# A change to a kernel

A Trainium2 kernel in raw Bass. Each change is traced through the code before it is run; then its result is given, and at the end why.

## The inputs

From the reference program:

~~~python
kernel_name = 'mk_lm_tower_d1_tok_ids768_r4_3e7bb3'
~~~

The reference program's inputs, by name, type and shape:

~~~text
x: int32 [64, 128]
fside_BSS_adj_cooc: float32 [64, 128, 128]
itok_BS_1_30519: int32 [64, 128]
fside_BSS_adj_het: float32 [64, 128, 128]
itok_BS_0_30521: int32 [64, 128]
fside_BSS_adj_isg: float32 [64, 128, 128]
itok_BS_1_30520: int32 [64, 128]
L0_tok_word_emb: float32 [30522, 192]
L0_tok_pos_emb: float32 [128, 192]
L0_tok_W_cooc: float32 [16, 192]
L0_tok_b_cooc: float32 [16]
L0_tok_W_het: float32 [16, 192]
L0_tok_b_het: float32 [16]
L0_tok_W_isg: float32 [16, 192]
L0_tok_b_isg: float32 [16]
L0_tok_W_proj: float32 [192, 240]
L0_tok_b_proj: float32 [192]
L0_tok_ln_gamma: float32 [192]
L0_tok_ln_beta: float32 [192]
L0_attn_w1: float32 [16, 3]
L0_attn_b1: float32 [16]
L0_attn_w2: float32 [16, 16]
L0_attn_b2: float32 [16]
L0_attn_w3: float32 [192, 16]
L0_attn_b3: float32 [192]
L0_attn_freq: float32 [16]
L0_attn_deltas_abs: float32 [192]
L0_attn_bias: float32 [192]
L0_ffn_Wr: float32 [8, 192]
L0_ffn_Wi: float32 [8, 768, 192]
L0_ffn_bi: float32 [8, 768]
L0_ffn_Wo: float32 [8, 192, 768]
L0_ffn_bo: float32 [8, 192]
~~~

## The kernel

This version passes the check below. Parts that the changes do not touch are left out, as marked.

~~~python
from contextlib import ExitStack
import concourse.bass as bass
from concourse import mybir
B, S, D = 64, 128, 192
V = 30522
GRAPHS, GD = 3, 16
E, F = 8, 768
D0 = 128
D1 = D - D0
PG = D1 + GRAPHS * GD
Q = 4
NQ = B // Q
FC = F // 128
WI, WO = 2 * F, FC * D
WE = WI + WO
UP, DOWN = WI + FC, WO + D
BLOB = UP + DOWN
XROW = 2 * D + 4
TS = 256
NT = (2 * B * S + E * (TS - 1)) // TS
NC = NT * TS // 128
CC = 8
NCH = D // CC
RING = 4
KG = GRAPHS * Q
QG = 4
GRP = QG * Q
NG = NQ // QG
XR = D // D1
HC = D // 2
PIECES = ((0, 8), (8, 24), (32, 32))
GROUPS = ((0, 32), (32, 32))
HALF = B // 2
W3 = 3
WB = 2
ROUNDS = -(-NT // WB)
FIRST = 3
AHEAD = 5
RX = 6
RY = 4
TG = 16
TB = B // TG
PICKS = 2 * TB
ID_0 = float((127 + 7 - B) * S)
NFFT = 2 * S
EPS_TOK, EPS_LN = 1e-12, 1e-5
TWO_PI = 6.283185307179586
# ... lines 48 to 50 left out
MAGIC = 12582912.0
SPARE = 2 * TS
LATE = 8
def tower(nc, t, out):
    fp32, bf16, i32, u32 = mybir.dt.float32, mybir.dt.bfloat16, mybir.dt.int32, mybir.dt.uint32
    ALU, ACT, AX = mybir.AluOpType, mybir.ActivationFunctionType, mybir.AxisListType
    ctx = ExitStack()
    with ctx:
        def sb(name, shape, dt=fp32):
            return ctx.enter_context(nc.sbuf_tensor(name, shape, dt))
        def sem(name):
            return ctx.enter_context(nc.semaphore(name))
        def repeat(ap, at, n):
            dims = [list(d) for d in ap.ap]
            dims.insert(at, [0, n])
            return bass.AP(tensor=ap.tensor, offset=ap.offset, ap=dims)
        def reverse(ap):
            dims = [list(d) for d in ap.ap]
            step, n = dims[-1]
            dims[-1] = [-step, n]
            return bass.AP(tensor=ap.tensor, offset=ap.offset + step * (n - 1), ap=dims)
        def after(eng, semaphore, value):
            if not isinstance(value, int) or value > 0:
                eng.wait_ge(semaphore, value)
        def steps(eng, n, body, first=1, last=0):
            for it in range(first):
                body(it)
            with eng.Fori(first, n - last) as it:
                body(it)
            for it in range(n - last, n):
                body(it)
        out_rows = out[0:B * S, :].rearrange("(b s) d -> b s d", s=S)
        kpad_d = nc.dram_tensor("kpad_d", (D, NFFT), fp32).ap()
        xtab_d = nc.dram_tensor("xtab_d", (B * S, XROW // 2), fp32).ap()
        blob_d = nc.dram_tensor("blob_d", (E, 128, BLOB), fp32).ap()
        def parts(room):
            up_w, down_w = room[:, 0:UP], room[:, UP:BLOB]
            return (up_w[:, 0:WI // 2].bitcast(bf16), up_w[:, WI // 2:WI].bitcast(bf16), up_w[:, WI:UP],
                    down_w[:, 0:WO // 2].bitcast(bf16), down_w[:, WO // 2:WO].bitcast(bf16), down_w[:, WO:DOWN])
        ident = sb("ident", [128, 128])
        identb = sb("identb", [128, 128], bf16)
        tri = sb("tri", [128, 128], bf16)
        ones_b = sb("ones_b", [128, 128], bf16)
        zero_f = sb("zero_f", [128, 2, D])
        iota_f = sb("iota_f", [128, 256])
        iota_r = sb("iota_r", [128, NC, 2], bf16)
        cst = sb("cst", [128, 128 + 128 + 256 + 128 + 1 + NC + 2 * TG])
        powers = cst[:, 641 + NC:641 + NC + 2 * TG].rearrange("p (k g) -> p k g", k=2)
        mean_w = sb("mean_w", [128, Q])
        cs = sb("cs", [128, 2, KG])
        ids_i = sb("ids_i", [128, 1 + GRAPHS, B], i32)
        wp0 = sb("wp0", [128, D])
        wp1 = sb("wp1", [PG, D])
        posb = sb("posb", [128, D])
        scale_shift = sb("scale_shift", [128, 2 * D])
        gamma, beta = scale_shift[:, 0:D], scale_shift[:, D:2 * D]
        wg = sb("wg", [128, 2, GRAPHS, 128])
        gbias = sb("gbias", [128, 1])
        wr = sb("wr", [128, XR, 128])
        onesf = sb("onesf", [128, E])
        junk = sb("junk", [128, 1])
        filt = sb("filt", [128, 2, 4])
        net = sb("net", [16, 16 + D + 3 + 16 + S])
        w2T, w3T, net_cols = net[:, 0:16], net[:, 16:16 + D], net[:, 16 + D:19 + D]
        w1T, net_z = net[0:3, 19 + D:35 + D], net[0:3, 35 + D:35 + D + S]
        kT = sb("kT", [128, 2, NFFT])
        emb_g = sb("emb_g", [128, 2, Q, D])
        ev_g = sb("ev_g", [128, 2, GRAPHS, Q, D])
        adj_s = sb("adj_s", [128, 2, GRAPHS, Q, 128])
        gt_s = sb("gt_s", [128, 2, KG])
        xt0 = sb("xt0", [128, 2, Q * 128])
        xt1 = sb("xt1", [128, 2, Q * 128])
        ys = sb("ys", [128, 2, Q, D])
        stats = sb("stats", [128, GRP, 6])
        mv = sb("mv", [128, GRP, 2])
        rs = sb("rs", [128, 3, HALF])
        ln1 = sb("ln1", [128, Q])
        ln2 = sb("ln2", [128, 2, 2, Q])
        ln3 = sb("ln3", [128, 2, B])
        Hs = sb("Hs", [128, B, D])
        start = Hs[:, B - 8:B, :].rearrange("p b d -> p (b d)")
        share_w = Hs[:, B - 9, 0:128]
        pos, bproj = start[:, 0:D], start[:, D:2 * D]
        posT0, posT1 = start[:, 2 * D:2 * D + 128], start[0:D1, 2 * D + 128:2 * D + 256]
        dec = start[:, 2 * D + 256:2 * D + 512].rearrange("p (c t) -> p c t", c=2)
        sinb = start[0:16, 2 * D + 512:2 * D + 1152].rearrange("p (n t) -> p n t", n=5)
        U_room = sb("U", [128, max(D * B, B * XROW // 2)])
        U = U_room[:, 0:D * B]
        Ut = U.rearrange("p (c b) -> p c b", b=B)
# ... lines 140 to 151 left out
        wsm = sb("wsm", [128, 4, B])
        rt = ev_g[:, :, :, :, :].rearrange("p a g q d -> p (a g q d)")
        toep = rt[:, 0:RING * CC * 128].rearrange("p (a c t) -> p a c t", a=RING, c=CC)
        at = [0]
        def carve(n):
            at[0] += n
            assert at[0] <= 2 * GRAPHS * Q * D
            return rt[:, at[0] - n:at[0]]
        oh = carve(2 * E * B).rearrange("p (k b e) -> p k b e", k=2, e=E)
# ... lines 161 to 163 left out
        def of_group(room, g):
            first, n = GROUPS[g]
            return room[:, E * first:E * (first + n)].rearrange("p (e b) -> p e b", e=E)
        cnt = carve(4 * E).rearrange("p (a e) -> p a e", a=4)
        slot = carve(2 * B)
# ... lines 169 to 186 left out
        def sums(i):
            return bank[5 + i // 2][:, (i % 2) * NC:(i % 2 + 1) * NC]
# ... lines 189 to 191 left out
        def carve_h(n):
            at_h[0] += n
            assert at_h[0] <= D * B
            return flat[:, at_h[0] - n:at_h[0]]
# ... lines 196 to 203 left out
        bank = [ctx.enter_context(nc.psum_tensor(f"bank{i}", [128, 512], fp32)) for i in range(8)]
# ... lines 205 to 209 left out
        filt_arg = sem("filt_arg")
        kpad_stored = sem("kpad_stored")
        kready = sem("kready")
        dec_done = sem("dec_done")
        pos_done = sem("pos_done")
        pos_t = sem("pos_t")
        pos_ts = sem("pos_ts")
        adj_in = [sem(f"adj_in{p}") for p in range(2)]
        emb_in = [sem(f"emb_in{p}") for p in range(2)]
        ev_in = [[sem(f"ev_in{p}{j}") for j in range(GRAPHS)] for p in range(2)]
        pool_turn = sem("pool_turn")
        sp_turn = sem("sp_turn")
        summed = sem("summed")
        colsum = sem("colsum")
        cs_ready = sem("cs_ready")
        emb_t = sem("emb_t")
        xt_ready = sem("xt_ready")
        gvec = sem("gvec")
        gt_ready = sem("gt_ready")
        gfeat = sem("gfeat")
        gfeat_ready = sem("gfeat_ready")
        proj = sem("proj")
        proj_read = sem("proj_read")
        ln_ready = sem("ln_ready")
        rows_done = sem("rows_done")
        moments_done = sem("moments_done")
        w_in = sem("w_in")
        w_hi = sem("w_hi")
        w_lo = sem("w_lo")
        w_out = sem("w_out")
        toep_in = [sem(f"toep_in{s}") for s in range(RING)]
        turned = sem("turned")
        conv = sem("conv")
        conv_read = sem("conv_read")
        rest_done = sem("rest_done")
        ln_done = sem("ln_done")
        xrow_out = sem("xrow_out")
# ... lines 247 to 284 left out
        N_LOADS = 17
        def landed_by(q):
            return 16 * (q // 2 + 1)
        def store_expert(eng, e):
            eng.wait_ge(w_lo, e + 1)
            eng.dma_start(blob_d[bass.ds(e, 1), :, :].rearrange("e p x -> p (e x)"), blob[:, :]).then_inc(w_out, 16)
        @block.sync
        def _(sp):
            n = [0]
            def load(dst, src):
                n[0] += 1
                sp.dma_start(dst, src).then_inc(loaded, 16)
            sp.dma_start(ids_i[:, :, :], t["ids"].rearrange("p (j b) -> p j b", j=1 + GRAPHS)).then_inc(ids_in, 16)
            load(cst[:, :], t["cst"])
            load(wp0[:, :], t["WpT"][0:D0, :])
            load(wp1[:, :], t["WpT"][D0:D0 + PG, :])
            load(pos[:, :], t["pos"])
            load(bproj[:, :], t["b_proj"].partition_broadcast(128))
            load(scale_shift[:, :], t["gamma_beta"].partition_broadcast(128))
            pitch = 2 * GRAPHS * 128
            for c, first, rows in ((0, 0, D0), (1, 128 - D1, D1)):
                own = bass.AP(tensor=wg, offset=first * pitch + c * GRAPHS * 128 + D1,
                              ap=[[pitch, rows], [128 + GD, GRAPHS], [1, GD]])
                load(own, t["WgT"][c * D0:c * D0 + rows, :].rearrange("d (j g) -> d j g", j=GRAPHS))
            load(gbias[D1:PG, :], t["gbias"])
            for h in range(2):
                e = slice(h * E, (h + 1) * E)
                load(wr[:, h, e], t["WrT"][0:D0, :])
                load(wr[h * D1:(h + 1) * D1, 2, e], t["WrT"][D0:D, :])
            load(filt[:, 0, 0:3], t["filt"][0:D0, :])
            load(filt[0:D1, 1, 0:3], t["filt"][D0:D, :])
            load(net[:, 0:19 + D], t["net"])
            load(net[0:3, 19 + D:35 + D + S], t["net_in"])
            assert n[0] == N_LOADS, n[0]
            def load_adj(i, p):
                for j in range(GRAPHS):
                    sp.dma_start(adj_s[:, p, j, :, :].rearrange("p r h -> p (r h)"),
                                 t["adj"][j][bass.ds(i * Q, Q), :, :].rearrange("b (c r) h -> (b c) (r h)", r=Q)).then_inc(adj_in[p], 16)
            def load_expert(e):
                sp.dma_start(wst[:, :], t["wsrc"][bass.ds(e, 1), :, :].rearrange("e p x -> p (e x)")).then_inc(w_in, 16)
                bi, bo = parts(blob)[2], parts(blob)[5]
                sp.dma_start(bi, t["bi"][bass.ds(e, 1), :, :].rearrange("e p x -> p (e x)")).then_inc(w_in, 16)
                sp.dma_start(bo,
                              t["bo"][bass.ds(e, 1), :, :].rearrange("e o x -> o (e x)").to_broadcast([128, D])).then_inc(w_in, 16)
            load_adj(0, 0)
            load_adj(1, 1)
            load_expert(0)
            with sp.Fori(0, NQ // 2 - 1) as it:
                for p in range(2):
                    sp.wait_ge(colsum, 2 * it + p + 1)
                    load_adj(2 * it + p + 2, p)
                sp.wait_ge(w_out, 16 * (it + 1))
                sp.sem_inc(sp_turn, 1)
                load_expert(it + 1)
            sp.wait_ge(kready, 2)
            sp.dma_start(kpad_d[0:D0, :], kT[:, 0, :]).then_inc(kpad_stored, 16)
            sp.dma_start(kpad_d[D0:D, :], kT[0:D1, 1, :]).then_inc(kpad_stored, 16)
            sp.wait_ge(kpad_stored, 32)
            def load_toep(c, s):
                src = bass.AP(tensor=kpad_d.tensor, offset=c * (CC * NFFT), ap=[[1, 128], [NFFT, CC], [1, 128]])
                sp.dma_start(toep[:, s, :, :], src).then_inc(toep_in[s], 16)
            sp.wait_ge(gvec, NQ)
            for s in range(RING):
                load_toep(s, s)
            store_expert(sp, E - 1)
            with sp.Fori(1, NCH // RING) as it:
                for s in range(RING):
                    sp.wait_ge(turned, it * RING + s + 1 - RING)
                    load_toep(it * RING + s, s)
            def store_rows(g):
                sp.dma_start(out_rows[bass.ds(g * GRP, GRP), :, :].rearrange("b s d -> s b d"),
                             Hs[:, bass.ds(g * GRP, GRP), :]).then_inc(h_out, 16)
            def store_inputs(g):
                sp.wait_ge(wts_done, g // 2 + 1)
                sp.sem_inc(sp_turn, 1)
                sp.wait_ge(ln_done, QG * (g + 1))
                sp.sem_inc(sp_turn, 1)
                sp.dma_start(xtab_d[bass.ds(g * (GRP * S), GRP * S), :].rearrange("(b s) x -> s b x", s=S),
                             xrow_f[:, bass.ds(g * GRP, GRP), :]).then_inc(xrow_out, 16)
            sp.wait_ge(cast_done, 1)
# ... lines 365 to 374 left out
            def expert(q):
                return sp.value_load(eid[0:1, bass.ds(q, 1)], min_val=0, max_val=E - 1)
            def load_up(e, w):
                sp.dma_start(wbuf[w][:, 0:UP], blob_d[bass.ds(e, 1), :, 0:UP].rearrange("e p x -> p (e x)")).then_inc(wi_in[w], 16)
            def load_down(e, w):
                sp.dma_start(wbuf[w][:, UP:BLOB], blob_d[bass.ds(e, 1), :, UP:BLOB].rearrange("e p x -> p (e x)")).then_inc(wo_in[w], 16)
# ... lines 381 to 383 left out
            def reload_up(q, w):
                e, held = expert(q), expert(q - WB)
                sp.wait_ge(gelu, FC // 2 * (q - WB + 1))
                sp.sem_inc(sp_turn, 1)
                with sp.If(e != held):
                    load_up(e, w)
                with sp.Else():
                    sp.sem_inc(wi_in[w], 16)
            def reload_down(q, w):
                e, held = expert(q), expert(q - WB)
                sp.wait_ge(biased, q - WB + 1)
                sp.sem_inc(sp_turn, 1)
                with sp.If(e != held):
                    load_down(e, w)
                with sp.Else():
                    sp.sem_inc(wo_in[w], 16)
            def reload(it):
                for w in range(WB):
                    q = WB * it + w
                    if isinstance(q, int) and q >= NT:
                        break
                    reload_up(q, w)
                    if not (isinstance(q, int) and q == WB):
                        reload_down(q - 1, 1 - w)
            reload(1)
            with sp.Fori(2, ROUNDS - 1) as it:
                reload(it)
            reload(ROUNDS - 1)
            reload_down(NT - 1, (NT - 1) % WB)
            sp.wait_ge(h_out, 16 * (NG + 1))
            for h in range(2):
                for a in range(2):
                    sp.wait_ge(scat[h][a], landed_by(NT - 1 - (NT - 1 - a) % 2))
        @block.gpsimd
        def _(pool):
            def gathers(i):
                p = i % 2
                if i > 0:
                    pool.wait_ge(ev_in[1 - p][0], 16 * Q * ((i - 1) // 2 + 1))
                after(pool, emb_t, i - 1)
                for b in range(Q):
                    pool.indirect_dma_start(emb_g[:, p, b, :], None, t["word_emb"],
                                            bass.IndirectOffsetOnAxis(ap=ids_i[:, 0, i * Q + b:i * Q + b + 1], axis=0)).then_inc(emb_in[p], 16)
                after(pool, gvec, i - 1)
                for j in range(GRAPHS):
                    if j == 2:
                        pool.wait_ge(emb_in[p], 16 * Q * (i // 2 + 1))
                    elif i > 0:
                        pool.wait_ge(ev_in[1 - p][j + 1], 16 * Q * ((i - 1) // 2 + 1))
                    for b in range(Q):
                        pool.indirect_dma_start(ev_g[:, p, j, b, :], None, t["word_emb"],
                                                bass.IndirectOffsetOnAxis(ap=ids_i[:, 1 + j, i * Q + b:i * Q + b + 1], axis=0)).then_inc(ev_in[p][j], 16)
            pool.wait_ge(ids_in, 16)
            for i in range(NQ):
                gathers(i)
            for c in range(D0 // CC, NCH):
                k = c * CC - D0
                pool.wait_ge(conv_read, c + 1)
                nc.gpsimd.tensor_copy(rest_h[:, :, k:k + CC], Hs[:, :, c * CC:(c + 1) * CC]).then_inc(rest_done, 1)
            def fetch(q):
                after(pool, hid, q - RX + 1)
                for h in range(2):
                    pool.indirect_dma_start(xg_f[:, q % RX, h, :], None, xtab_d,
                                            bass.IndirectOffsetOnAxis(ap=id_g[:, 2 * q + h:2 * q + h + 1], axis=0)).then_inc(xg_in[q % RX], 16)
            def add_rows(q):
                before = held[q] if q in held else landed_by(q - 1)
                for h in range(2):
                    if q > 1:
                        pool.wait_ge(scat[h][q % 2], landed_by(q - 2))
                    if q > 0:
                        pool.wait_ge(scat[h][(q - 1) % 2], before)
                        pool.sem_inc(pool_turn, 1)
                pool.wait_ge(yo_ready, q + 1)
                for h in range(2):
                    pool.indirect_dma_start(out, bass.IndirectOffsetOnAxis(ap=id_s[:, 2 * q + h:2 * q + h + 1], axis=0), yo[:, q % RY, h, :], None,
                                            compute_op=ALU.add).then_inc(scat[h][q % 2], 16)
            pool.wait_ge(xrow_out, 16 * NG)
            pool.wait_ge(w_out, 16 * E)
            pool.wait_ge(ids_done, 1)
            for q in range(FIRST):
                fetch(q)
            held = {NT - LATE + k: pool.value_load(late[0:1, k:k + 1], min_val=landed_by(NT - LATE - 3), max_val=landed_by(NT - 2)) for k in range(LATE)}
            pool.wait_ge(h_out, 16 * (NG + 1))
            fetched = FIRST
            for q in range(NT):
                while fetched < min(NT, q + FIRST + 1 + min(q // 2, AHEAD - FIRST)):
                    fetch(fetched)
                    fetched += 1
# ... lines 472 to 476 left out
        def _(pe):
            mm = nc.tensor.matmul
            pe.wait_ge(loaded, 16 * N_LOADS)
            mm(bank[7][0:16, 0:128], w1T, net_z, start=True, stop=True).then_inc(filt_step, 1)
            nc.tensor.transpose(bank[1][:, 0:128], pos[:, 0:D0], cst[:, 0:128])
            nc.tensor.transpose(bank[1][0:D1, 128:256], pos[:, D0:D], cst[:, 0:128]).then_inc(pos_t, 1)
            pe.wait_ge(pos_ts, 1)
            mm(bank[2][:, 0:D], posT0[:, :], wp0[:, :], start=True, stop=False)
            mm(bank[2][:, 0:D], posT1[:, :], wp1[0:D1, :], start=False, stop=True).then_inc(pos_t, 1)
            pe.wait_ge(cast_done, 1)
            for r in range(XR):
# ... lines 488 to 490 left out
            def filter_layer(n):
                pe.wait_ge(filt_in, n)
                if n == 1:
                    mm(bank[7][0:16, 128:256], w2T, sinb[:, 3, :], start=True, stop=True).then_inc(filt_step, 1)
                else:
                    mm(bank[7][:, 256:384], w3T[:, 0:D0], sinb[:, 4, :], start=True, stop=True)
                    mm(bank[7][0:D1, 384:512], w3T[:, D0:D], sinb[:, 4, :], start=True, stop=True).then_inc(filt_step, 1)
                    pe.wait_ge(kready, 2)
            def column_means(i, p):
                pe.wait_ge(summed, i + 1)
                after(pe, cs_ready, i)
                for j in range(GRAPHS):
                    k = p * KG + j * Q
                    last = mm(bank[0][:, k:k + Q], adj_s[:, p, j, 0, :], mean_w[:, :], start=True, stop=True)
                last.then_inc(colsum, 1)
            def turn_embeddings(it, i, p):
                after(pe, xt_ready, i)
                pe.wait_ge(emb_in[p], 16 * Q * (it + 1))
                for b in range(Q):
                    nc.tensor.transpose(bank[1][:, b * 128:(b + 1) * 128], emb_g[:, p, b, 0:D0], ident[:, :])
                    last = nc.tensor.transpose(bank[2][0:D1, b * 128:(b + 1) * 128], emb_g[:, p, b, D0:D], ident[:, :])
                last.then_inc(emb_t, 1)
            def graph_vectors(it, i, p):
                pe.wait_ge(cs_ready, i + 1)
                after(pe, gfeat_ready, i)
                for j in range(GRAPHS):
                    pe.wait_ge(ev_in[p][j], 16 * Q * (it + 1))
                    for b in range(Q):
                        k = j * Q + b
                        mm(bank[3][:, k:k + 1], ev_g[:, p, j, b, 0:D0], cs[:, p, k:k + 1], start=True, stop=True)
                        last = mm(bank[3][:, 16 + k:17 + k], ev_g[:, p, j, b, D - 128:D], cs[:, p, k:k + 1], start=True, stop=True)
                last.then_inc(gvec, 1)
            def graph_features(i):
                pe.wait_ge(gt_ready, i + 1)
                for j in range(GRAPHS):
                    for c in range(2):
                        last = mm(bank[3][:, 256:256 + Q], wg[:, c, j, :], gt_s[:, c, j * Q:(j + 1) * Q],
                                  start=j == 0 and c == 0, stop=j == GRAPHS - 1 and c == 1)
                last.then_inc(gfeat, 1)
            def project(i, p):
                after(pe, proj_read, i - 1)
                pe.wait_ge(gfeat_ready, i + 1)
                for b in range(Q):
                    ps = bank[4 + 2 * p + b // 2][:, (b % 2) * D:(b % 2 + 1) * D]
                    mm(ps, xt0[:, p, b * 128:(b + 1) * 128], wp0[:, :], start=True, stop=False)
                    last = mm(ps, xt1[0:PG, p, b * 128:(b + 1) * 128], wp1[:, :], start=False, stop=True)
                last.then_inc(proj, 1)
            def pair(it):
                for p in range(2):
                    i = 2 * it + p
                    opening = isinstance(it, int) and it == 0
                    turn_embeddings(it, i, p)
                    if not (isinstance(i, int) and i == NQ - 1):
                        column_means(i + 1, 1 - p)
                    graph_vectors(it, i, p)
                    graph_features(i)
                    if opening and p == 1:
                        filter_layer(2)
                    project(i, p)
                    if opening and p == 0:
                        filter_layer(1)
            column_means(0, 0)
            steps(pe, NQ // 2, pair, last=1)
            pe.wait_ge(rows_done, NQ)
            def chunk(it, s):
                c = it * RING + s
                pe.wait_ge(turned, c + 1)
                for k in range(CC):
                    n = 2 if k < CC - 1 else 1
                    last = mm(bank[6 + s % 2][:, k * B:(k + n) * B], tp[:, s % 2, k, :],
                              Ut[:, bass.ds(c * CC + k, n), :].rearrange("p c b -> p (c b)"), start=True, stop=True)
                last.then_inc(conv, 1)
            for s in range(RING):
                if s >= 2:
# ... lines 565 to 570 left out
            def turn_quad(i):
                if i == 0:
                    pe.wait_ge(conv_read, NCH)
                after(pe, xnT_ready, i - 1)
                to = (bank[1], bank[2]) if i % 2 == 0 else (bank[5], bank[6])
                for h in range(Q // 2):
                    b = i * Q + 2 * h
                    if i == 0 and h == 0:
                        pe.wait_ge(rest_done, NCH - D0 // CC)
                    for c, part in enumerate((Hs[:, b, 0:D0], Hs[:, b + 1, 0:D0], rest_h[:, b:b + 2, :].rearrange("p b d -> p (b d)"))):
                        c += XR * h
                        last = nc.tensor.transpose(to[c // 4][:, c % 4 * 128:c % 4 * 128 + 128], part, ident[:, :])
                last.then_inc(xn_t, 1)
            def score(i):
                p = i % 2
                g = next(k for k, (first, n) in enumerate(GROUPS) if i * Q < first + n)
                pe.wait_ge(xnT_ready, i + 1)
                after(pe, chosen, g - 1)
                for h in range(Q // 2):
                    at_h = (i * Q - GROUPS[g][0] + 2 * h) * E
                    for r in range(XR):
                        last = mm(bank[3 + g % 2][:, at_h:at_h + 128], xnT[:, p, XR * h + r, :], wr[:, r, :], start=r == 0, stop=r == XR - 1)
                last.then_inc(logits, 1)
            def rank(g):
                pe.wait_ge(hot_ready, g + 1)
                first, n = GROUPS[g]
                place = bank[7][:, E * first:E * (first + n)]
                by_row = lambda ap: ap.rearrange("p e b -> p b e")
                mm(place, tri[:, :], by_row(of_group(ohb, g)), start=True, stop=False)
                last = mm(place, ones_b[:, :], by_row(of_group(cum, g)), start=False, stop=g == 0)
                for k in range(g):
                    ends = of_group(cum, k)[:, :, GROUPS[k][1] - 1]
                    last = mm(place, ones_b[:, :], repeat(ends, 1, n), start=False, stop=k == g - 1)
                last = mm(bank[0][:, 0:E], ones_b[:, :], of_group(cum, g)[:, :, n - 1], start=g == 0, stop=g == len(GROUPS) - 1)
                last.then_inc(ranks, 1)
            pe.wait_ge(router_ready, 1)
            turn_quad(0)
            for i in range(NQ):
                if i + 1 < NQ:
                    turn_quad(i + 1)
                score(i)
# ... lines 612 to 617 left out
            for x in (5, 6):
                mm(bank[x][:, 0:2 * NC], zero_b, ramp, start=True, stop=False)
            for g in range(TG):
                pe.wait_ge(hot_p_ready, g + 1)
# ... lines 622 to 628 left out
            def idle_passes(n):
                for _ in range(n):
                    mm(bank[2][:, 0:128], zero_b, identb[:, :], start=True, stop=True)
            idle_passes(45)
            pe.wait_ge(ids_done, 1)
            idle_passes(40)
            xT_ps = bank[0][:, :].bitcast(bf16)
            def turn_rows(q):
                pe.wait_ge(x_lo, q + 1)
                for h in range(2):
                    for c in range(3):
                        last = nc.tensor.transpose(xT_ps[:, c * TS + h * 128:c * TS + h * 128 + 128],
                                                   xs[:, q % 2, h, c * 128:(c + 1) * 128], identb[:, :])
                last.then_inc(xg_t, 1)
            def up_tile(q):
# ... lines 644 to 648 left out
                for f in range(FC):
                    if f % 2 == 0:
                        after(pe, gelu, FC // 2 * (q - 1) + f // 2 + 1)
                    ps = bank[2 + f // 2][:, (f % 2) * TS:(f % 2 + 1) * TS]
                    a = slice(f * 128, (f + 1) * 128)
                    r = slice(F + f * 128, F + (f + 1) * 128)
                    mm(ps, hi[:, a], x0, start=True, stop=False)
                    mm(ps, hi[:, a], x2, start=False, stop=False)
                    mm(ps, lo[:, a], x0, start=False, stop=False)
                    mm(ps, hi[:, r], x1, start=False, stop=False)
                    last = mm(ps, lo[:, r], x1, start=False, stop=True)
                    if f % 2:
                        last.then_inc(up, 1)
            def down_tile(q):
# ... lines 663 to 665 left out
                pe.wait_ge(hid, q + 1)
                after(pe, biased, q - W3 + 1)
                for h in range(2):
                    ps = bank[5 + w][:, h * D:(h + 1) * D]
                    for f in range(FC):
                        c = slice(f * D, (f + 1) * D)
                        n = slice(h * 128, (h + 1) * 128)
                        mm(ps, hh[w][:, f, n], hi[:, c], start=f == 0, stop=False)
                        mm(ps, hh[w][:, f, n], lo[:, c], start=False, stop=False)
# ... lines 675 to 685 left out
        def _(act):
            f = nc.scalar.activation
            act.wait_ge(pos_t, 1)
            f(posT0[:, :], bank[1][:, 0:128], ACT.Copy)
            f(posT1[:, :], bank[1][0:D1, 128:256], ACT.Copy).then_inc(pos_ts, 1)
            def filter_sine(n):
                act.wait_ge(filt_arg, n + 1)
                f(sinb[:, 3 + n, :], sinb[:, 2, :], ACT.Sin).then_inc(filt_in, 1)
            def filter_decay():
                trow = cst[:, 512:640]
                f(dec[:, 0, :], trow, ACT.Exp, scale=filt[:, 0, 3:4])
                f(dec[0:D1, 1, :], trow[0:D1, :], ACT.Exp, scale=filt[0:D1, 1, 3:4]).then_inc(dec_done, 1)
            filter_sine(0)
            act.wait_ge(cast_done, 1)
            act.wait_ge(loaded, 16 * N_LOADS)
            def column_copy(i, p):
                act.wait_ge(colsum, i + 1)
                after(act, gvec, i - 1)
                f(cs[:, p, :], bank[0][:, p * KG:(p + 1) * KG], ACT.Copy).then_inc(cs_ready, 1)
            def embedding_copy(i, p):
                act.wait_ge(emb_t, i + 1)
                after(act, proj, i - 1)
                f(xt0[:, p, :], bank[1][:, :], ACT.Copy)
                f(xt1[0:D1, p, :], bank[2][0:D1, :], ACT.Copy).then_inc(xt_ready, 1)
            def graphs(i, p):
                act.wait_ge(gvec, i + 1)
                f(gt_s[:, 0, :], bank[3][:, 0:KG], ACT.Copy)
                f(gt_s[:, 1, :], bank[3][:, 16:16 + KG], ACT.Copy).then_inc(gt_ready, 1)
                act.wait_ge(gfeat, i + 1)
                f(xt1[D1:PG, p, :].rearrange("p (b s) -> p b s", b=Q), repeat(bank[3][D1:PG, 256:256 + Q], 2, 128), ACT.Relu,
                  bias=gbias[D1:PG, :]).then_inc(gfeat_ready, 1)
            def normal(i, p):
                act.wait_ge(ln_ready, i + 1)
                for b in range(Q):
                    last = f(Ut[:, :, bass.ds(i * Q + b, 1)].rearrange("p c b -> p (c b)"),
                             Hs[:, bass.ds(i * Q + b, 1), :].rearrange("p b d -> p (b d)"), ACT.Identity,
                             scale=ln2[:, p, 0, b:b + 1], bias=ln2[:, p, 1, b:b + 1])
                last.then_inc(rows_done, 1)
            def split_hi(e):
                act.wait_ge(w_in, 48 * (e + 1))
                f(parts(blob)[0], wst[:, 0:WI], ACT.Copy)
                f(parts(blob)[3], wst[:, WI:WE], ACT.Copy).then_inc(w_hi, 1)
            def pairs(it):
                for p in range(2):
                    i = 2 * it + p
                    embedding_copy(i, p)
                    if not (isinstance(i, int) and i == NQ - 1):
                        column_copy(i + 1, 1 - p)
                    graphs(i, p)
# ... lines 735 to 741 left out
                if not (isinstance(it, int) and it > 0):
                    store_expert(act, it)
            column_copy(0, 0)
            steps(act, NQ // 2, pairs, last=1)
            def turn(it, s):
                act.wait_ge(toep_in[s], 16 * (it + 1))
                after(act, conv, it * RING + s - 1)
                f(tp[:, s % 2, :, :], reverse(toep[:, s, :, :]), ACT.Copy).then_inc(turned, 1)
            turn(0, 0)
            turn(0, 1)
            normal(NQ - 1, 1)
            for s in range(2, RING):
                turn(0, s)
            with act.Fori(1, NCH // RING) as it:
                for s in range(RING):
                    turn(it, s)
            def seeds(k):
                first, n = PIECES[k]
                b = slice(first, first + n)
                act.wait_ge(var_ready, k + 1)
                f(seed[:, 1, b], seed[:, 0, b], ACT.Sqrt, scale=-2.0).then_inc(seed_ready, 1)
            def turned_for(b):
                return max(0, min(NQ, -(-((b + 1) * XROW // 2 - 72 * B) // (Q * D1))))
            def row_part(b):
                if b % Q == 0:
                    act.wait_ge(moments_done, next(k for k, (first, n) in enumerate(PIECES) if b < first + n) + 1)
                last = f(xrow_f[:, b, 0:D], Hs[:, b, :], ACT.Identity, scale=ln3[:, 0, b:b + 1], bias=ln3[:, 1, b:b + 1])
                if b % Q == Q - 1:
                    last.then_inc(ln_done, 1)
            def turned_parts(i):
                p = i % 2
                src = (bank[1], bank[2]) if p == 0 else (bank[5], bank[6])
                act.wait_ge(xn_t, i + 1)
                after(act, logits, i - 1)
                f(xnT[:, p, 0:4, :], src[0][:, :].rearrange("p (c n) -> p c n", c=4), ACT.Copy)
                f(xnT[:, p, 4:6, :], src[1][:, 0:256].rearrange("p (c n) -> p c n", c=2), ACT.Copy).then_inc(xnT_ready, 1)
            def gap_exp(h):
                act.wait_ge(gap_ready, h + 1)
                b = slice(h * HALF, (h + 1) * HALF)
                f(wsm[:, 1, b], wsm[:, 0, b], ACT.Exp).then_inc(exp_done, 1)
            f(junk[:, :], mean_w[:, 0:1], ACT.Sqrt)
            done = 0
            for i in range(NQ):
                turned_parts(i)
                if i in (0, 5, 12):
                    seeds((0, 5, 12).index(i))
                if i == NQ - 1:
                    gap_exp(0)
                while done < min(3 * (i - 1), 8 + 3 * max(0, i - 6)):
                    assert turned_for(done) <= i + 1
                    row_part(done)
# ... lines 793 to 798 left out
            for g in range(TG):
                act.wait_ge(hot_q_ready, g + 1)
                after(act, pick_used, g - 1)
                for k in range(2):
                    m = slice(k * TB // 2, (k + 1) * TB // 2)
                    last = f(hot_s[:, g % 2, m, :, :], hot_q[:, g % 2, m, :, :], ACT.Copy, scale=powers[:, k, g:g + 1])
                last.then_inc(hot_s_ready, 1)
            def row_hi(q):
                act.wait_ge(xg_in[q % RX], 32 * (q // RX + 1))
                after(act, xg_t, q - 1)
                f(xs[:, q % 2, :, 0:D], xg_f[:, q % RX, :, 0:D], ACT.Copy).then_inc(x_hi, 1)
            row_hi(0)
            act.wait_ge(h_out, 16 * (NG + 1))
            def hidden(q, w):
                bi = parts(wbuf[q % WB])[2]
                for c in range(0, FC, 2):
                    act.wait_ge(up, FC // 2 * q + c // 2 + 1)
                    for d in (c, c + 1):
                        ps = bank[2 + c // 2][:, (d % 2) * TS:(d % 2 + 1) * TS]
                        f(hh[w][:, d, :], ps, ACT.Gelu, bias=bi[:, d:d + 1])
                        last = f(hf[w][:, d, :], ps, ACT.Gelu, bias=bi[:, d:d + 1])
                    last.then_inc(gelu, 1)
            for q in range(NT):
                if q + 1 < NT:
                    row_hi(q + 1)
                after(act, down, q - W3 + 1)
                hidden(q, q % W3)
        @block.vector
        def _(dve):
            v = nc.vector
            fence = dve.drain
            dve.wait_ge(loaded, 16 * N_LOADS)
            v.tensor_copy(ident[:, :], cst[:, 0:128])
            v.tensor_copy(identb[:, :], cst[:, 0:128])
            v.tensor_scalar(tri[:, :], cst[:, 128:256], -1.0, None, ALU.add)
            v.tensor_copy(iota_f[:, :], cst[:, 256:512])
            v.tensor_copy(iota_r[:, :, :], repeat(cst[:, 256:256 + NC], 2, 2))
            v.memset(ones_b[:, :], 1.0)
            v.memset(zero_f[:, :, :], 0.0)
            v.memset(mean_w[:, :], 0.0)
            for h in range(2):
                v.memset(wr[:, h, (1 - h) * E:(2 - h) * E], 0.0)
                v.memset(wr[h * D1:(h + 1) * D1, 2, (1 - h) * E:(2 - h) * E], 0.0)
            v.memset(wr[:, :, 2 * E:128], 0.0)
            v.memset(share_w, 1.0 / D)
            v.memset(onesf[:, :], 1.0)
            v.tensor_scalar(rev_e[:, :], cst[:, 256:256 + E], -1.0, float(E), ALU.mult, ALU.add)
            fence()
            for b in range(Q):
                v.memset(mean_w[b * 128 // Q:(b + 1) * 128 // Q, b:b + 1], 1.0 / 128)
            v.memset(kT[:, :, S:NFFT], 0.0)
            v.memset(wg[0:128 - D1, 1, :, :], 0.0)
            for j in range(GRAPHS):
                for c, first in ((0, 0), (1, 128 - D1)):
                    v.memset(wg[first:128, c, j, 0:D1 + j * GD], 0.0)
                    v.memset(wg[first:128, c, j, D1 + (j + 1) * GD:128], 0.0)
            v.tensor_scalar(filt[:, 0, 3:4], filt[:, 0, 0:1], -1.0, None, ALU.mult)
            v.tensor_scalar(filt[0:D1, 1, 3:4], filt[0:D1, 1, 0:1], -1.0, None, ALU.mult).then_inc(cast_done, 1)
            def filter_argument(n):
                dve.wait_ge(filt_step, n + 1)
                fence()
                v.tensor_scalar(sinb[:, 0, :], bank[7][0:16, n * 128:(n + 1) * 128], net_cols[:, n:n + 1], net_cols[:, 2:3], ALU.add, ALU.mult)
                fence()
                v.tensor_scalar(sinb[:, 1, :], sinb[:, 0, :], 1.0 / TWO_PI, MAGIC, ALU.mult, ALU.add)
                fence()
                v.tensor_scalar(sinb[:, 1, :], sinb[:, 1, :], MAGIC, None, ALU.subtract)
                src = sinb[:, 0, :]
                if n:
                    dve.wait_ge(filt_in, n)
# ... lines 868 to 871 left out
                fence()
                v.tensor_scalar(sinb[:, 2, :], sinb[:, 2, :], 3.1415925, -3.1415925, ALU.min, ALU.max).then_inc(filt_arg, 1)
            def filter_taps():
                dve.wait_ge(filt_step, 3)
                dve.wait_ge(dec_done, 1)
                for c, n in ((0, D0), (1, D1)):
                    kk = kT[0:n, c, 0:S]
                    v.tensor_scalar(kk, bank[7][0:n, 256 + 128 * c:384 + 128 * c], filt[0:n, c, 1:2], 1.0 / NFFT, ALU.add, ALU.mult)
                    fence()
                    v.tensor_tensor(kk, kk, dec[0:n, c, :], ALU.mult)
                    fence()
                    v.tensor_tensor(kT[0:n, c, S - 1:S], kT[0:n, c, S - 1:S], filt[0:n, c, 2:3], ALU.add).then_inc(kready, 1)
# ... lines 884 to 886 left out
            for h in range(2):
                e = slice(h * E, (h + 1) * E)
                half = slice(h * D1, (h + 1) * D1)
                v.tensor_tensor(wr[:, h, e], wr[:, h, e], bank[5][:, e], ALU.subtract)
                last = v.tensor_tensor(wr[half, 2, e], wr[half, 2, e], bank[5][half, e], ALU.subtract)
# ... lines 892 to 908 left out
            def aggregate(n):
                fence()
                for b in range(n):
                    v.bn_aggr(mv[:, b, :], stats[:, b, :])
                fence()
            def moments(n, src):
                for b in range(n):
                    v.bn_stats(stats[:, b, :], src(b))
                aggregate(n)
            def rows(i, p):
                dve.wait_ge(proj, i + 1)
                for h in range(Q // 2):
                    last = v.tensor_tensor(ys[:, p, 2 * h:2 * h + 2, :], bank[4 + 2 * p + h][:, 0:2 * D].rearrange("p (b d) -> p b d", b=2),
                                           repeat(posb[:, :], 1, 2), ALU.add)
                last.then_inc(proj_read, 1)
                fence()
                moments(Q, lambda b: ys[:, p, b, :])
# ... lines 926 to 938 left out
            def split_lo(e):
                dve.wait_ge(w_hi, e + 1)
                hi_up, lo_up, _, hi_down, lo_down, _ = parts(blob)
                v.tensor_tensor(lo_up, wst[:, 0:WI], hi_up, ALU.subtract)
                v.tensor_tensor(lo_down, wst[:, WI:WE], hi_down, ALU.subtract).then_inc(w_lo, 1)
            def row_sums(i, p, turn):
                dve.wait_ge(adj_in[p], 16 * GRAPHS * turn)
                a = adj_s[:, p, :, :, :]
                v.tensor_tensor(a[:, :, 0:2, :], a[:, :, 0:2, :], a[:, :, 2:4, :], ALU.add)
                fence()
                v.tensor_tensor(a[:, :, 0, :], a[:, :, 0, :], a[:, :, 1, :], ALU.add).then_inc(summed, 1)
# ... lines 950 to 952 left out
            def pairs(it):
                if not (isinstance(it, int) and it == NQ // 2 - 1):
                    row_sums(2 * it + 2, 0, it + 2)
                rows(2 * it, 0)
                if isinstance(it, int) and it == 0:
                    filter_argument(1)
                    filter_taps()
                if not (isinstance(it, int) and it > 0):
                    split_lo(it)
                if not (isinstance(it, int) and it == NQ // 2 - 1):
                    row_sums(2 * it + 3, 1, it + 2)
                rows(2 * it + 1, 1)
# ... lines 965 to 970 left out
            def add_conv(it, s):
                c = it * RING + s
                dve.wait_ge(conv, c + 1)
                h = Hs[:, :, bass.ds(c * CC, CC)]
                v.tensor_tensor(h, h, bank[6 + s % 2][:, :].rearrange("p (c b) -> p b c", b=B), ALU.add).then_inc(conv_read, 1)
            fence()
            def block_stats(r, places):
                for b in places:
                    v.bn_stats(hstats[:, b, r, :], Hs[:, b:b + 1, r * D1:(r + 1) * D1].rearrange("p b d -> p (b d)"))
# ... lines 980 to 992 left out
            def variances(k):
                first, n = PIECES[k]
                block_stats(2, range(first, first + n))
                fence()
                for b in range(first, first + n):
                    v.bn_aggr(hmv[:, b, :], hstats[:, b, :, :])
                fence()
                b = slice(first, first + n)
                v.tensor_scalar(seed[:, 0, b], hmv[:, b, 1], EPS_LN, -0.5, ALU.add, ALU.mult).then_inc(var_ready, 1)
# ... lines 1002 to 1015 left out
            def choices(g):
                first, n = GROUPS[g]
                b = slice(first, first + n)
                dve.wait_ge(logits, (first + n) // Q)
                lg = bank[3 + g % 2][:, 0:n * E].rearrange("p (b e) -> p b e", b=n)
                rev = repeat(rev_e[:, :], 1, n)
# ... lines 1022 to 1038 left out
            def hot_sum(g):
                first, n = GROUPS[g]
                b = slice(first, first + n)
                flat_e = lambda ap: ap.rearrange("p e b -> p (e b)")
                v.tensor_tensor(of_group(ohb, g).rearrange("p e b -> p b e"), oh[:, 0, b, :], oh[:, 1, b, :], ALU.add)
                fence()
                v.tensor_tensor_scan(flat_e(of_group(cum, g)), flat_e(seg), flat_e(of_group(ohb, g)), 0.0,
                                     ALU.mult, ALU.add).then_inc(hot_ready, 1)
            def gaps(h):
                b = slice(h * HALF, (h + 1) * HALF)
                v.tensor_tensor(wsm[:, 0, b], wsm[:, 0, b], ln3[:, 0, b], ALU.mult).then_inc(gap_ready, 1)
            def shares(h):
                b = slice(h * HALF, (h + 1) * HALF)
                dve.wait_ge(exp_done, h + 1)
                v.tensor_scalar(wsm[:, 2, b], wsm[:, 1, b], 1.0, None, ALU.add)
                fence()
                v.reciprocal(wsm[:, 3, b], wsm[:, 2, b])
                fence()
                v.tensor_copy(xrow_f[:, b, D], wsm[:, 3, b])
                v.scalar_tensor_tensor(xrow_f[:, b, D + 1], wsm[:, 1, b], 1.0, wsm[:, 3, b], ALU.subtract, ALU.mult).then_inc(wts_done, 1)
# ... lines 1059 to 1099 left out
            def one_hot(out, places, g, width):
                here = places[:, g, :, :].rearrange("p k (m i) -> p (k m) i", i=2)
                return v.tensor_tensor(out, repeat(iota_r[:, 0:width, :], 1, PICKS // 2), repeat(here, 2, width), ALU.is_equal)
            for g in range(TG):
# ... lines 1104 to 1107 left out
                if g == 1:
                    dve.wait_ge(eid_turned, 1)
                    v.tensor_scalar(eid[:, :], bank[1][0:1, 0:NT], float(E - 1), None, ALU.min).then_inc(eid_done, 1)
            raw = bank[1][0:1, :]
            assert (NT - LATE) % 2 == 1
# ... lines 1113 to 1144 left out
            def row_lo(q):
                dve.wait_ge(x_hi, q + 1)
                rows, split = xg_f[:, q % RX, :, :], xs[:, q % 2, :, :]
                v.tensor_tensor(split[:, :, D:D + D1], rows[:, :, D0:D], split[:, :, D0:D], ALU.subtract)
                v.tensor_tensor(split[:, :, D + D1:2 * D], rows[:, :, 0:D0], split[:, :, 0:D0], ALU.subtract).then_inc(x_lo, 1)
            def transposed(q, w):
                dve.wait_ge(xg_t, q + 1)
                v.tensor_copy(xgT[:, w, :, :], bank[0][:, :].bitcast(bf16)[:, 0:3 * TS].rearrange("p (c n) -> p c n", c=3)).then_inc(xgT_ready, 1)
            def weights(q, w):
                for h in range(2):
                    v.scalar_tensor_tensor(wk[:, w, h:h + 1], xg_f[:, q % RX, h, D + 1:D + 2], row_k[:, 2 * q + h:2 * q + h + 1],
                                           xg_f[:, q % RX, h, D:D + 1], ALU.mult, ALU.add)
            def split_hidden(q, w, blocks):
                for c in blocks:
                    dve.wait_ge(gelu, FC // 2 * q + c // 2 + 1)
                    last = v.tensor_tensor(hl[w][:, c:c + 2, :], hf[w][:, c:c + 2, :], hh[w][:, c:c + 2, :], ALU.subtract)
                return last
            def bias_out(q):
                w, x = q % W3, q % RY
                for h in range(2):
                    if q >= RY:
                        dve.wait_ge(scat[h][q % 2], landed_by(q - RY))
                dve.wait_ge(down, q + 1)
                v.tensor_tensor(yo[:, x, :, :], bank[5 + w][:, 0:2 * D].rearrange("p (h d) -> p h d", h=2),
                                repeat(parts(wbuf[q % WB])[5], 1, 2), ALU.add).then_inc(biased, 1)
                fence()
                for h in range(2):
                    last = v.tensor_scalar(yo[:, x, h, :], yo[:, x, h, :], wk[:, w, h:h + 1], None, ALU.mult)
                last.then_inc(yo_ready, 1)
# ... lines 1174 to 1190 left out
def kernel(**inputs):
# ... lines 1192 to 1195 left out
    L = "L0_tok_"
# ... lines 1197 to 1200 left out
    cst = np.concatenate([np.eye(128, dtype=np.float32), (r[:, None] < r[None, :]).astype(np.float32),
                          np.tile(np.arange(256, dtype=np.float32), (128, 1)), np.tile(t[::-1], (128, 1)), r[:, None],
# ... lines 1203 to 1229 left out
    for name, x in arrays.items():
        feeds[f"in_{name}"] = np.ascontiguousarray(x)
        handles[name] = nc.dram_tensor(f"in_{name}", x.shape, mybir.dt.from_np(x.dtype), kind="ExternalInput").ap()
    handles["adj"] = [handles[f"adj{j}"] for j in range(GRAPHS)]
    out = nc.dram_tensor("out_0", (B * S + SPARE, D), mybir.dt.float32, kind="ExternalOutput").ap()
# ... lines 1235 to 1238 left out
~~~

## The check

Each version is built for the chip and then run in the instruction-level simulator with its race detector on. The run must end, and the outputs must be finite and agree with the reference within bounds. A version can fail by a data race, a semaphore race, a deadlock, NaN or inf, wrong values, a read of memory that it has not written, or a refusal by the build. The simulator fills memory that was never written with NaN and refuses most reads of bytes that still belong to an earlier tile.

## Change 1, to the kernel above

~~~diff
--- before.py
+++ after.py
@@ -97,7 +97,8 @@
         cst = sb("cst", [128, 128 + 128 + 256 + 128 + 1 + NC + 2 * TG])
         powers = cst[:, 641 + NC:641 + NC + 2 * TG].rearrange("p (k g) -> p k g", k=2)
         mean_w = sb("mean_w", [128, Q])
-        cs = sb("cs", [128, 2, KG])
+        cs = sb("cs", [128, 2, KG + 32])
+        pick_b = sb("pick_b", [128, Q])
         ids_i = sb("ids_i", [128, 1 + GRAPHS, B], i32)
         wp0 = sb("wp0", [128, D])
         wp1 = sb("wp1", [PG, D])
@@ -118,6 +119,7 @@
         ev_g = sb("ev_g", [128, 2, GRAPHS, Q, D])
         adj_s = sb("adj_s", [128, 2, GRAPHS, Q, 128])
         gt_s = sb("gt_s", [128, 2, KG])
+        gsum = [ev_g[:, p, 0, 0:GRAPHS, :].rearrange("p b d -> p (b d)") for p in range(2)]
         xt0 = sb("xt0", [128, 2, Q * 128])
         xt1 = sb("xt1", [128, 2, Q * 128])
         ys = sb("ys", [128, 2, Q, D])
@@ -225,6 +227,8 @@
         emb_t = sem("emb_t")
         xt_ready = sem("xt_ready")
         gvec = sem("gvec")
+        gsum_ready = sem("gsum_ready")
+        gpick = sem("gpick")
         gt_ready = sem("gt_ready")
         gfeat = sem("gfeat")
         gfeat_ready = sem("gfeat_ready")
@@ -343,7 +347,7 @@
             def load_toep(c, s):
                 src = bass.AP(tensor=kpad_d.tensor, offset=c * (CC * NFFT), ap=[[1, 128], [NFFT, CC], [1, 128]])
                 sp.dma_start(toep[:, s, :, :], src).then_inc(toep_in[s], 16)
-            sp.wait_ge(gvec, NQ)
+            sp.wait_ge(gpick, NQ)
             for s in range(RING):
                 load_toep(s, s)
             store_expert(sp, E - 1)
@@ -424,7 +428,7 @@
                 for b in range(Q):
                     pool.indirect_dma_start(emb_g[:, p, b, :], None, t["word_emb"],
                                             bass.IndirectOffsetOnAxis(ap=ids_i[:, 0, i * Q + b:i * Q + b + 1], axis=0)).then_inc(emb_in[p], 16)
-                after(pool, gvec, i - 1)
+                after(pool, gpick, i - 1)
                 for j in range(GRAPHS):
                     if j == 2:
                         pool.wait_ge(emb_in[p], 16 * Q * (i // 2 + 1))
@@ -515,11 +519,24 @@
                 after(pe, gfeat_ready, i)
                 for j in range(GRAPHS):
                     pe.wait_ge(ev_in[p][j], 16 * Q * (it + 1))
+                    if j == 2:
+                        after(pe, proj_read, i - 1)
+                    n = min(D, 512 - j * D)
                     for b in range(Q):
                         k = j * Q + b
-                        mm(bank[3][:, k:k + 1], ev_g[:, p, j, b, 0:D0], cs[:, p, k:k + 1], start=True, stop=True)
-                        last = mm(bank[3][:, 16 + k:17 + k], ev_g[:, p, j, b, D - 128:D], cs[:, p, k:k + 1], start=True, stop=True)
+                        rows = slice(32 * b, 32 * b + 32)
+                        last = mm(bank[3][rows, j * D:j * D + n], cs[:, p, k:k + 32], ev_g[:, p, j, b, 0:n], start=True, stop=True)
+                for b in range(Q):
+                    k = 2 * Q + b
+                    last = mm(bank[5 + 2 * p][32 * b:32 * b + 32, 2 * D:3 * D - n], cs[:, p, k:k + 32], ev_g[:, p, 2, b, n:D], start=True, stop=True)
                 last.then_inc(gvec, 1)
+            def graph_columns(i, p):
+                pe.wait_ge(gsum_ready, i + 1)
+                for j in range(GRAPHS):
+                    for c, first in ((0, 0), (1, D - 128)):
+                        last = mm(bank[3][:, 16 * c + j * Q:16 * c + (j + 1) * Q], gsum[p][:, j * D + first:j * D + first + 128], pick_b[:, :],
+                                  start=True, stop=True)
+                last.then_inc(gpick, 1)
             def graph_features(i):
                 pe.wait_ge(gt_ready, i + 1)
                 for j in range(GRAPHS):
@@ -543,6 +560,7 @@
                     if not (isinstance(i, int) and i == NQ - 1):
                         column_means(i + 1, 1 - p)
                     graph_vectors(it, i, p)
+                    graph_columns(i, p)
                     graph_features(i)
                     if opening and p == 1:
                         filter_layer(2)
@@ -701,7 +719,7 @@
             def column_copy(i, p):
                 act.wait_ge(colsum, i + 1)
                 after(act, gvec, i - 1)
-                f(cs[:, p, :], bank[0][:, p * KG:(p + 1) * KG], ACT.Copy).then_inc(cs_ready, 1)
+                f(cs[:, p, 0:KG], bank[0][:, p * KG:(p + 1) * KG], ACT.Copy).then_inc(cs_ready, 1)
             def embedding_copy(i, p):
                 act.wait_ge(emb_t, i + 1)
                 after(act, proj, i - 1)
@@ -709,6 +727,10 @@
                 f(xt1[0:D1, p, :], bank[2][0:D1, :], ACT.Copy).then_inc(xt_ready, 1)
             def graphs(i, p):
                 act.wait_ge(gvec, i + 1)
+                n = 3 * D - 512
+                f(gsum[p][:, 0:512], bank[3][:, :], ACT.Copy)
+                f(gsum[p][:, 512:3 * D], bank[5 + 2 * p][:, 2 * D:2 * D + n], ACT.Copy).then_inc(gsum_ready, 1)
+                act.wait_ge(gpick, i + 1)
                 f(gt_s[:, 0, :], bank[3][:, 0:KG], ACT.Copy)
                 f(gt_s[:, 1, :], bank[3][:, 16:16 + KG], ACT.Copy).then_inc(gt_ready, 1)
                 act.wait_ge(gfeat, i + 1)
@@ -836,6 +858,8 @@
             v.memset(ones_b[:, :], 1.0)
             v.memset(zero_f[:, :, :], 0.0)
             v.memset(mean_w[:, :], 0.0)
+            v.memset(pick_b[:, :], 0.0)
+            v.memset(cs[:, :, :], 0.0)
             for h in range(2):
                 v.memset(wr[:, h, (1 - h) * E:(2 - h) * E], 0.0)
                 v.memset(wr[h * D1:(h + 1) * D1, 2, (1 - h) * E:(2 - h) * E], 0.0)
@@ -846,6 +870,7 @@
             fence()
             for b in range(Q):
                 v.memset(mean_w[b * 128 // Q:(b + 1) * 128 // Q, b:b + 1], 1.0 / 128)
+                v.memset(pick_b[b * 128 // Q:b * 128 // Q + 1, b:b + 1], 1.0)
             v.memset(kT[:, :, S:NFFT], 0.0)
             v.memset(wg[0:128 - D1, 1, :, :], 0.0)
             for j in range(GRAPHS):
~~~

### Trace

1. The diff, hunk by hunk.
 - `cs` grows from KG = 12 to 44 columns per parity; `pick_b` [128, 4] is new.
 - `gsum[p]` is a view of `ev_g[:, p, 0, 0:3, :]`, 576 fp32 columns.
 - Semaphores `gsum_ready` and `gpick` are added.
 - SP's Toeplitz loads and Pool's gathers wait on `gpick` where they waited on `gvec`.
 - `graph_vectors` writes 32-row strips of bank 3 over all 512 columns, then columns 384:448 of bank `5 + 2 * p`. A `proj_read` wait comes before j == 2.
 - `graph_columns` turns `gsum` through `pick_b` into bank 3, and `pair` calls it.
 - ACT copies into `cs[:, p, 0:KG]`, evacuates both banks into `gsum`, then waits for `gpick`.
 - DVE zeroes `cs` and `pick_b`, then sets ones in `pick_b`.

2. Shapes. For j = 0, 1, 2, `n = min(D, 512 - j * D)` gives 192, 192, 128, so bank 3 is filled at 0:192, 192:384 and 384:512. The tail runs with n = 128: `2 * D:3 * D - n` is 384:448, 64 columns, against `ev_g[..., 128:192]`, also 64. The largest k is 11, and k + 32 = 43 stays inside 44. Each output stays inside one 2 KiB bank.

3. Does the strip trick give the old numbers? Column 0 of `cs[:, p, k:k + 32]` is the wanted weight vector, so row 32b of the strip holds the sum for batch b. The other 31 rows are finite sums using other weights or the zero pad. `pick_b` has its only ones at row 32b, column b. The product `gsum.T @ pick_b` is therefore the D-slice of batch b, in column `16 * c + j * Q + b`. With c = 1, `first` = 64 matches the old `D - 128:D`. `gt_s` reads columns 0:12 and 16:28, exactly those written.

4. Is the `cs` pad or `pick_b` read before it is written? DVE's two zero memsets precede a `fence()`, the ones follow it, and the increment of `cast_done` comes later on the same queue. PE and ACT both wait for `cast_done` 1 before the pair loop. All 128 rows of both are covered, so no NaN enters.

5. Are the operands legal? The outputs start at partitions 0, 32, 64 and 96, which the Trainium skill's TensorE page gives as column-tile positions. Every group is a single matmul with start and stop, and different column tiles may share a bank. ACT reads PSUM and writes SBUF; no DMA touches PSUM. For space, `cs` adds 256 bytes and `pick_b` 16 per partition; the total cannot be formed from the printed lines.

6. `gsum` overwrites gathered data. ACT waits `gvec, i + 1` first, so all sixteen matmuls of iteration i have consumed `ev_g[:, p]`. `graph_columns` waits `gsum_ready, i + 1`, set by the second of two in-order ACT copies. Pool's gathers(i) reuse parity p after `after(pool, gpick, i - 1)`: for i = 2 that is `gpick` 1, meaning columns of iteration 0 are done. For i = 15 it is 14, meaning iteration 13. SP's `gpick` 16 protects `toep`, the same bytes. The alias closes.

7. Can the new waits cycle? For i = 0: `gvec` 1, ACT copies, `gsum_ready` 1, PE columns, `gpick` 1, ACT `gt_s`, `gt_ready` 1, features. In iteration i PE needs `proj_read` i - 1, produced by rows(i - 2), whose project was issued two iterations earlier. At i = 15 it needs 14, from rows(13). No cycle appears in the printed lines.

8. Bank 3 reuse. graph_vectors(i) waits `gfeat_ready` i, so ACT's earlier Relu read of 256:260 is finished. graph_columns waits for the full-bank copy, and features wait `gt_ready`. Bank 3 is handed over one engine at a time.

9. Bank 5 + 2p against projection. project uses banks 4, 5 for p = 0 and 6, 7 for p = 1, columns 0:384. The new tail for i = 2 writes bank 5, and `proj_read` 1 says DVE finished with iteration 0's projection. DVE may meanwhile read rows(1) from banks 6 and 7, which are different banks. The router's read of bank 5 precedes row_sums in the DVE program, and PE's chain through `summed` 1 and `cs_ready` 1 orders it.

10. Bank 7 has another user in the opening: the filter network. filter_layer(1), after project(0), writes `bank[7][0:16, 128:256]` and raises `filt_step` to 2. DVE's pairs(0) does row_sums(2), rows(0), then `filter_argument(1)`, which reads `bank[7][0:16, 128:256]`. Is that read finished before graph_vectors(1) writes `bank[5 + 2 * p]` = bank 7?

11. PE's path from filter_layer(1) to that write:
 - turn_embeddings(1) needs `xt_ready` 1 and `emb_in[1]`.
 - column_means(2) needs `summed` 3 and `cs_ready` 2. `summed` 3 comes from row_sums(2), which DVE runs before rows(0) and so before the filter read.
 - graph_vectors(1) needs `cs_ready` 2, `gfeat_ready` 1 and `ev_in[1][j]`. Column copy 1 and graphs(0) do not depend on the filter read.
 - `after(pe, proj_read, i - 1)` has value 0 at i = 1 and emits no wait.
 Part of pairs on ACT is left out, but the `cs_ready` and `gfeat_ready` increments needed here are issued in pairs(0), p = 0, before that gap. After the opening `ids_in` wait, the gathers on Pool wait on `emb_t`, `gpick` and gather semaphores only.

12. So nothing orders DVE's read of bank 7, partitions 0:16, with PE's write of bank 7, partitions 0:32 for b = 0. The byte columns differ (128:256 against 384:448), but the Trainium skill's PSUM page states that a TensorE write and a VectorE read of one bank and quadrant collide even at disjoint columns. ACT's copy from bank 7 in graphs(1) is likewise unordered with that DVE read. Before the change PE's next write to bank 7 was filter_layer(2), which waits `filt_in` 2 and hence the DVE read.

13. Does filter_layer(2) clobber the tail, since it writes `bank[7][0:D1, 384:512]`? It runs after graph_columns(1), which waited `gsum_ready` 2, so ACT's copy is done. `kready` 2 then holds project(1). That ordering closes.

14. Weighing. Values, initialisation, aliasing and semaphore counts hold. The open point is step 11: in iteration 1 bank 7 is still being read by DVE's filter step while PE is free to write it. The gathers for iteration 1 may delay PE past the read in actual time, so a detector that looks only at overlapping bytes or actual overlap could let it go. Judged by ordering per bank, it is a PSUM bank conflict, and the forecast is a data race.

Verdict before the run: it fails with a data race (chance of passing: 42 in 100).

### Result

The version failed with a data race.

~~~text
PsumBankConflict: PSUM bank conflict (core 0): DVE READ(bank7) and the earlier PE WRITE(bank7) both use PSUM bank 7, partitions 0-31, and nothing orders them: the earlier instruction is PE instruction #83 and engine DVE is only synchronized with PE instructions through #59.
Prior Instruction I-3104 :  PE Matmult out=[dt.float32@bank7_set+384:[[512, 32], [1, 64]]] in=[dt.float32@ev_g_set+3968:[[4608, 128], [1, 64]], dt.float32@cs_set+52:[[88, 128], [1, 32]]] start_tensor_calc=True stop_tensor_calc=True tile_size=(128, 32) tile_position=(0, 0) 
Current Instruction I-12013 : DVE TensorScalarPtr out=[dt.float32@Hs_set+11648:[[12288, 16], [1, 128]]] in=[dt.float32@bank7_set+128:[[512, 16], [1, 128]], dt.float32@net_set+209:[[355, 16], [1, 1]], dt.float32@net_set+210:[[355, 16], [1, 1]]] op0=AluOpType.add reverse0=False op1=AluOpType.mult reverse1=False apply_transpose=False is_tensor_scalar_addr=False is_scalar_tensor_tensor=False is_tensor_tensor_scan=False negate_second_output=False 
~~~

## Trying a fix

Steps 10 to 12 found it: PE #83 is the iteration 1 tail for b = 0 (bank7+384, partitions 0-31); I-12013 is `filter_argument(1)` reading bank7+128. At i = 1, PE needs `filt_arg` 2 before the tail; that also orders ACT's later copy.

~~~diff
--- before.py
+++ after.py
@@ -527,4 +527,6 @@
                         rows = slice(32 * b, 32 * b + 32)
                         last = mm(bank[3][rows, j * D:j * D + n], cs[:, p, k:k + 32], ev_g[:, p, j, b, 0:n], start=True, stop=True)
+                if isinstance(i, int) and i == 1:
+                    pe.wait_ge(filt_arg, 2)
                 for b in range(Q):
                     k = 2 * Q + b
~~~

DVE raises `filt_arg` to 2 after its fenced read, so the tail and ACT's copy follow it. DVE needs only `proj` 1, `filt_step` 2 and `filt_in` 1, which precede this wait, so no cycle shows. Later bank 7 uses are held by `gsum_ready`, `filt_step` 3 and `kready`. No space is added. Left-out lines, numerical bounds and a hidden second conflict remain the risks, and they look small. Chance of passing: 87 in 100.

The patched version passed the check.

The run confirms that the wait orders the bank 7 pair without a deadlock; the patched version was not run on a chip. The patch cures the fault and keeps the whole change. It gives up overlap between iteration 1's tail and the rest of `filter_argument(1)`. The wait could also stand earlier in `graph_vectors`. The forecast's "DVE needs only" is false: `row_sums(2, 0, 2)` first waits for `adj_in[0]` 96.

## Why change 1 failed

The deciding rule is in the Trainium skill's PSUM page: two engines conflict per bank and 32-partition quadrant, even at disjoint columns. Before the change, `filter_layer(2)` was PE's next write to that bank, and its `filt_in` wait protected the read. A chip would be harmed whenever the two overlap in time: `PSUM_COLLISION` and wrong read data. Such an overlap was not run.

The trace in hindsight. Steps 10 to 12 decided it, with step 11 finding the absent wait at i = 1 and step 12 the shared quadrant. The message settles step 14's doubt about a detector that looks only at overlapping bytes: this one judges by bank and partitions. One side claim in step 12, that ACT's copy from bank 7 is "likewise unordered with that DVE read", rests on left-out lines: where ACT calls `filter_sine(1)` is not printed, and its `filt_arg` 2 wait would order the copy if it came first. In the patched version the copy is ordered either way, since it waits for `gvec` 2, which PE raises after its own `filt_arg` wait.

To carry over. When matmul output moves into spare columns of a PSUM bank, list every other user of that bank and quadrant, one-time opening work included, and check each new wait at the first trips, where `after` with a value of 0 emits nothing.
